# A change to a kernel

A Trainium2 kernel in raw Bass. Each change is traced through the code before it is run; then its result is given, and at the end why.

## The inputs

The reference program's inputs, by name, type and shape:

~~~text
x: float32 [64, 64, 1024]
cond_128: float32 [64, 128]
fside_S_0: float32 [64]
L0_cond_weight: float32 [64, 16, 9]
L0_cond_c_weight: float32 [64, 128]
L0_ffn_kernel: float32 [1024, 1024]
L0_ffn_bias: float32 [1024]
~~~

## The kernel

This version passes the check below. Lines that stand in the diff are not repeated here, as marked.

~~~python
from contextlib import ExitStack
import concourse.bass as bass
from concourse import mybir
ALU = mybir.AluOpType
ACT = mybir.ActivationFunctionType
F32 = mybir.dt.float32
F32R = mybir.dt.float32r
BF16 = mybir.dt.bfloat16
I16 = mybir.dt.int16
AX_X = mybir.AxisListType.X
P = 128
N, C, L = 64, 64, 1024
GROUPS, TAPS, C_DIM = 4, 9, 128
CG = C // GROUPS
Q = P // CG
BLOCKS = L // Q
WIN = BLOCKS + 1
PAD = TAPS // 2
NS = P // CG
TILES = N // NS * GROUPS
F = 1024
HALF = 512
NH = HALF // BLOCKS
JH = HALF // P
TINY = 2.0 ** -126
# ... lines 26 to 33 stand in the diff
            return ctx.enter_context(nc.sbuf_tensor(name, shape, dt))
        def ps(name, shape, dt=F32):
            return ctx.enter_context(nc.psum_tensor(name, shape, dt))
        def sem(name):
            return ctx.enter_context(nc.semaphore(name))
        ident = sb("ident", [P, P], F32)
        ident_b = sb("ident_b", [P, P], BF16)
        ones = sb("ones", [P, P], F32)
        mask = sb("mask", [P, NS], F32)
        same = sb("same", [P, CG], F32)
        same_b = sb("same_b", [P, Q, CG], F32)
        warm = sb("warm", [P, 2], F32)
        select = sb("select", [P, N], F32R)
        w_raw = sb("w_raw", [P, 2, Q, GROUPS, CG], F32)
        w_hi = sb("w_hi", [P, 2, GROUPS, Q, CG], F32R)
        w_lo = sb("w_lo", [P, 2, GROUPS, Q, CG], F32R)
# ... lines 50 to 67 stand in the diff
        b_int = sb("b_int", [P, F], I16)
        bq = sb("bq", [P, F], F32)
        xwin = sb("xwin", [P, XWIN, NS * WIN], F32)
        x_hi = sb("x_hi", [P, XSPLIT, NS, WIN], F32R)
        x_lo = sb("x_lo", [P, XSPLIT, NS, WIN], F32R)
        col_max = sb("col_max", [P, 2, NS, Q], F32)
        scale8 = sb("scale8", [P, 2, NS], F32)
        inv8 = sb("inv8", [P, 2, NS], F32)
        picked = sb("picked", [P, 2, NS], F32)
        row_scale = sb("row_scale", [P, RSRING], F32)
        a_int = sb("a_int", [P, 2, NS * BLOCKS], I16)
        a_t = sb("a_t", [P, LEVELS, Q, NS, CG], BF16)
        y = sb("y", [P, YRING, F], F32)
        y_max = sb("y_max", [P, 2], F32)
        y_scale = sb("y_scale", [P, 2], F32)
# ... lines 83 to 89 stand in the diff
        spread_ps = small_ps[:, 0:NS * Q]
        cmax_ps = small_ps[:, NS * Q:NS * Q + NS]
        rmax_ps = small_ps[:, NS * Q + NS:NS * Q + 2 * NS]
# ... lines 93 to 103 stand in the diff
            "a_made", "dense_made0", "dense_made1", "scaled0", "scaled1", "biased0", "biased1",
# ... lines 105 to 111 stand in the diff
        def wait(eng, name, value):
            if value > 0:
                eng.wait_ge(s[name] if isinstance(name, str) else name, value)
        def there(t):
            return 0 <= t < TILES
        def half(h):
# ... lines 118 to 130 stand in the diff
            for ch in range(2):
# ... lines 132 to 142 stand in the diff
            for k in range(1, TILES + TAIL + 1):
                if XWIN <= k + XWIN - 1 < TILES:
                    load_xwin(k + XWIN - 1)
                t = k - TAIL
                if there(t):
                    at = t % ORING
                    sp.wait_ge(summed[at], nth(t, ORING))
                    sp.dma_start(out[t], o_sb[:, at, :]).then_inc(stored[at], 16)
            for at in range(ORING):
                sp.wait_ge(stored[at], 16 * (TILES // ORING))
        @block.gpsimd
        def _(pool):
            pool.memset(ones[:], 1.0).then_inc(s["ones_made"], 1)
            pool.wait_ge(s["ones_made"], 1)
# ... lines 157 to 163 stand in the diff
                at = t % XSPLIT
                pool.tensor_tensor(x_lo[:, at].rearrange("p n b -> p (n b)"),
# ... lines 166 to 178 stand in the diff
                at = t % YRING
                pool.tensor_tensor(y[:, at, half(h)], y[:, at, half(h)], bq[:, half(h)],
                                   ALU.add).then_inc(s[f"biased{h}"], 1)
            def add_x(t):
# ... lines 183 to 195 stand in the diff
                if there(k - TAIL):
                    add_x(k - TAIL)
        @block.scalar
# ... lines 199 to 208 stand in the diff
                         ).then_inc(s["w_hi_made"], 1)
            def round_x(t):
                wait(act, xwin_in[t % XWIN], nth(t, XWIN))
                wait(act, "conv_made", t - XSPLIT + 1)
# ... lines 213 to 241 stand in the diff
                               ).then_inc(s["b_rounded"], 1)
                act.wait_ge(s["b_rounded"], 1)
                act.activation(bq[:], b_int[:], ACT.Copy, scale=b_stat[:, 1:2]
                               ).then_inc(s["b_made"], 1)
            def take_levels(t):
                wait(act, "a_turned", t + 1)
                wait(act, "dense_made0", t - LEVELS + 1)
                wait(act, "dense_made1", t - LEVELS + 1)
                act.copy(a_t[:, t % LEVELS].rearrange("b q j o -> b j q o"),
                         turn_ps[:].rearrange("b j (q o) -> b j q o", q=Q)
                         ).then_inc(s["a_made"], 1)
            def quantise(t):
                at, o_at = t % 2, t % ORING
                wait(act, "y_inv_made", t + 1)
                wait(act, "y_dequantised", t - 1)
                act.activation(y_int[:, at], y[:, t % YRING, :], ACT.Copy,
                               scale=y_inv[:, at:at + 1]).then_inc(s["y_rounded"], 1)
                if t >= ORING:
                    act.wait_ge(stored[o_at], nth(t - ORING, ORING))
                wait(act, "y_rounded", t + 1)
# ... lines 262 to 285 stand in the diff
        @block.tensor
# ... lines 287 to 293 stand in the diff
                wait(pe, "a_rounded", t - 1)
                wait(pe, "hi_made", t + 1)
                for hs in range(2):
                    ns = slice(n0 + hs * NH, n0 + (hs + 1) * NH)
                    mm = pe.matmul(
                        conv_ps[:, at, hs, :].rearrange("p (n b) -> p n b", n=NH),
                        ctx2[:, g].rearrange("k q o -> k (q o)"),
                        select[:, ns].unsqueeze(2).to_broadcast([P, NH, BLOCKS]),
                        start=True, stop=False, skip_group_check=True)
                for x, w in ((x_hi, w_hi), (x_hi, w_lo), (x_lo, w_hi)):
                    if x is x_lo:
                        wait(pe, "lo_made", t + 1)
                    for ch in range(2):
                        for hs in range(2):
                            mm = pe.matmul(
                                conv_ps[:, at, hs, :].rearrange("p (n b) -> p n b", n=NH),
                                w[:, ch, g].rearrange("p q o -> p (q o)"),
                                x[:, x_at, hs * NH:(hs + 1) * NH, ch:ch + BLOCKS],
                                start=False, stop=False, skip_group_check=True)
                mm.then_inc(s["conv_made"], 1)
            def spread_max(t):
                wait(pe, "col_max_masked", t + 1)
                if t == 0:
                    pe.wait_ge(s["same_b_made"], 1)
                pe.matmul(spread_ps, same_b[:].rearrange("p q o -> p (q o)"),
                          col_max[:, t % 2].rearrange("p n q -> p (n q)"),
                          start=True, stop=True).then_inc(s["max_spread"], 1)
            def turn_levels(t):
                wait(pe, "a_rounded", t + 1)
                wait(pe, "a_made", t)
                for j in range(NS):
                    mm = pe.transpose(turn_ps[:, j, :].bitcast(BF16),
                                      a_int[:, t % 2, j * BLOCKS:(j + 1) * BLOCKS].bitcast(BF16),
                                      ident_b[:])
                mm.then_inc(s["a_turned"], 1)
            def dense(t, h):
# ... lines 330 to 383 stand in the diff
                              ).then_inc(s["same_made"], 1)
# ... lines 385 to 439 stand in the diff
                                  apply_absolute_value=True).then_inc(s["b_max_made"], 1)
                dve.wait_ge(s["b_max_made"], 1)
                dve.tensor_scalar(b_stat[:, 1:2], b_stat[:, 0:1], 1.0 / 32767, TINY, ALU.mult,
                                  ALU.max).then_inc(s["b_scale_made"], 1)
                dve.wait_ge(s["b_scale_made"], 1)
                dve.reciprocal(b_stat[:, 2:3], b_stat[:, 1:2]).then_inc(s["b_inv_made"], 1)
            def scale_half(t, h):
                wait(dve, f"dense_made{h}", t + 1)
                wait(dve, "y_rounded", t - YRING + 1)
                dve.scalar_tensor_tensor(out=y[:, t % YRING, half(h)], in0=dense_ps[:, h, :],
                                         scalar=row_scale[:, t % RSRING:t % RSRING + 1],
                                         in1=k_scale_b[:, half(h)],
                                         op0=ALU.mult, op1=ALU.mult).then_inc(s[f"scaled{h}"], 1)
            def column_max(t):
                wait(dve, "conv_made", t + 1)
                dve.tensor_reduce(cmax_ps,
                                  conv_ps[:, t % 2].rearrange("p h (n b) -> p (h n) b", b=BLOCKS),
                                  AX_X, ALU.max, apply_absolute_value=True
                                  ).then_inc(s["col_max_made"], 1)
                wait(dve, "col_max_made", t + 1)
                wait(dve, "max_spread", t - 1)
                if t == 0:
                    dve.wait_ge(s["mask_made"], 1)
                dve.tensor_tensor(col_max[:, t % 2], cmax_ps.unsqueeze(2).to_broadcast([P, NS, Q]),
                                  mask[:].unsqueeze(1).to_broadcast([P, NS, Q]), ALU.mult
                                  ).then_inc(s["col_max_masked"], 1)
            def levels(t):
                at, r_at = t % 2, t % RSRING
                wait(dve, "max_spread", t + 1)
                dve.tensor_reduce(rmax_ps, spread_ps.rearrange("p (n q) -> p n q", q=Q),
                                  AX_X, ALU.max).then_inc(s["row_max_made"], 1)
                wait(dve, "row_max_made", t + 1)
                dve.tensor_scalar(scale8[:, at], rmax_ps, 1.0 / 127, TINY, ALU.mult,
                                  ALU.max).then_inc(s["scale_made"], 1)
                wait(dve, "scaled1", t - RSRING + 1)
                dve.tensor_tensor_reduce(out=picked[:, at], in0=rmax_ps, in1=mask[:],
                                         scale=1.0 / 127, scalar=0.0, op0=ALU.mult, op1=ALU.add,
                                         accum_out=row_scale[:, r_at:r_at + 1]
                                         ).then_inc(s["picked_made"], 1)
                wait(dve, "scale_made", t + 1)
                dve.reciprocal(inv8[:, at], scale8[:, at]).then_inc(s["inv_made"], 1)
                wait(dve, "inv_made", t + 1)
                wait(dve, "a_turned", t - 1)
                dve.tensor_tensor(a_int[:, at].rearrange("p (n b) -> p n b", b=BLOCKS),
                                  conv_ps[:, at].rearrange("p h (n b) -> p (h n) b", b=BLOCKS),
                                  inv8[:, at].unsqueeze(2).to_broadcast([P, NS, BLOCKS]), ALU.mult
                                  ).then_inc(s["a_rounded"], 1)
            def out_scale(t):
                at = slice(t % 2, t % 2 + 1)
                wait(dve, "biased0", t + 1)
                wait(dve, "biased1", t + 1)
                dve.tensor_reduce(y_max[:, at], y[:, t % YRING, :], AX_X, ALU.max,
                                  apply_absolute_value=True).then_inc(s["y_max_made"], 1)
                wait(dve, "y_max_made", t + 1)
                wait(dve, "y_dequantised", t - 1)
                dve.tensor_scalar(y_scale[:, at], y_max[:, at], 1.0 / 127, TINY, ALU.mult,
# ... lines 496 to 507 stand in the diff
                    scale_half(k - LAG[0], 0)
                if there(k):
# ... lines 510 to 519 stand in the diff
    import numpy as np
    import concourse.bacc as bacc
    from concourse.bass_utils import run_bass_kernel_spmd
    x = np.asarray(x).reshape(N // NS, NS, GROUPS, CG, L)
    padded = np.pad(x, ((0, 0),) * 4 + ((PAD, PAD),))
    windows = padded.reshape(N // NS, NS, GROUPS, CG, WIN, Q)[..., ::-1].transpose(0, 2, 5, 3, 1, 4)
    taps = np.asarray(L0_cond_weight).reshape(GROUPS, CG, CG, TAPS)[..., ::-1].transpose(2, 3, 0, 1)
# ... lines 527 to 532 stand in the diff
        "taps": toeplitz.reshape(2, P, Q * C),
# ... lines 534 to 540 stand in the diff
    nc = bacc.Bacc("TRN2", target_bir_lowering=False, num_devices=1)
    args = [nc.dram_tensor(k, v.shape, mybir.dt.from_np(v.dtype), kind="ExternalInput").ap()
            for k, v in arrays.items()]
    out = nc.dram_tensor("out", (TILES, P, F), F32, kind="ExternalOutput").ap()
    build(nc, *args, out)
    got = run_bass_kernel_spmd(nc, [arrays], core_ids=[0]).results[0]["out"]
    return np.ascontiguousarray(got.reshape(N // NS, GROUPS, NS, CG, F).transpose(0, 2, 1, 3, 4)
                                ).reshape(N, C, F)
~~~

## The check

Each version is built for the chip and then run in the instruction-level simulator with its race detector on. The run must end, and the outputs must be finite and agree with the reference within bounds. A version can fail by a data race, a semaphore race, a deadlock, NaN or inf, wrong values, a read of memory that it has not written, or a refusal by the build. The simulator fills memory that was never written with NaN and refuses most reads of bytes that still belong to an earlier tile.

## Change 1, to the kernel above

~~~diff
--- before.py
+++ after.py
@@ -26,8 +26,9 @@
 LAG = (2, 4)
 TAIL = LAG[1] + 1
 XWIN, XSPLIT, LEVELS, YRING, ORING, RSRING = 4, 3, 6, 5, 4, 8
-POOL_K = (2, 5, 7)
-DVE_K = (0, 1, 3, 4, 6)
+KB = F // P
+K_INT = 4
+ACT_K = (1, 3, 5, 7)
 def build(nc, xw, xr, wt, cond_t, cw_t, cond_bias, ker, bias, out):
     with ExitStack() as ctx:
         def sb(name, shape, dt):
@@ -50,18 +51,15 @@
         condt = sb("condt", [C_DIM, N], F32)
         cond2 = sb("cond2", [C_DIM, 2, N], F32)
         cwt = sb("cwt", [C_DIM, C], F32)
-        cbias = sb("cbias", [P, C], F32)
-        ctx_f = sb("ctx_f", [P, C], F32)
+        cbias = sb("cbias", [1, C], F32)
         ctx_r = sb("ctx_r", [P, C], F32R)
         ctx2 = sb("ctx2", [P, GROUPS, Q, CG], F32R)
-        k_raw = sb("k_raw", [P, Q, F], F32)
-        k_max = sb("k_max", [P, F], F32)
-        k_maxt = sb("k_maxt", [P, 2 * JH], F32)
-        k_scale = sb("k_scale", [P, 2 * JH], F32)
-        k_inv = sb("k_inv", [P, 2 * JH], F32)
+        k_raw = sb("k_raw", [P, KB, Q * P], F32)
+        k_max = sb("k_max", [P, KB], F32)
+        k_scale = sb("k_scale", [P, KB], F32)
+        k_inv = sb("k_inv", [P, KB], F32)
+        k_int = sb("k_int", [P, K_INT, Q * P], I16)
         k_scale_b = sb("k_scale_b", [P, F], F32)
-        k_inv_b = sb("k_inv_b", [P, F], F32)
-        k_int = sb("k_int", [P, Q, HALF], I16)
         kq = sb("kq", [P, Q, F], BF16)
         b_row = sb("b_row", [P, F], F32)
         b_stat = sb("b_stat", [P, 4], F32)
@@ -83,7 +81,6 @@
         y_inv = sb("y_inv", [P, 2], F32)
         y_int = sb("y_int", [P, 2, F], I16)
         o_sb = sb("o_sb", [P, ORING, F], F32)
-        k_abs = o_sb[:].rearrange("p r (h f) -> p (r h) f", f=HALF)
         conv_ps = ps("conv_ps", [P, 2, 2, HALF])
         dense_ps = ps("dense_ps", [P, 2, HALF])
         small_ps = ps("small_ps", [P, HALF])
@@ -93,11 +90,10 @@
         turn_ps = ps("turn_ps", [P, NS, P], I16)
         s = {name: sem(name) for name in (
             "cond_in", "b_in", "ones_made", "ident_made", "ident_b_made", "warm_made",
-            "mask_made", "same_made", "same_b_made", "k_max_cleared", "select_made", "cond_made", "ctx_mm",
-            "ctx_sum", "ctx_rounded", "ctx_made", "w_hi_made", "w_made",
-            "k_abs_made", "k_max_made", "k_turned", "k_maxt_made", "k_scale_made", "k_inv_made",
-            "k_inv_spread", "k_inv_copied", "k_scale_spread", "k_scale_copied", "k_rounded_dve",
-            "k_rounded_pool", "k_rounded_act", "k_made", "b_max_made", "b_scale_made", "b_inv_made",
+            "mask_made", "same_made", "same_b_made", "select_made", "cond_made", "ctx_mm",
+            "ctx_rounded", "ctx_made", "w_hi_made", "w_lo_made",
+            "k_max_made", "k_scale_made", "k_inv_made", "k_rounded_dve", "k_rounded_act",
+            "k_turned", "k_taken", "b_max_made", "b_scale_made", "b_inv_made",
             "b_rounded", "b_made",
             "hi_made", "lo_made", "conv_made", "col_max_made", "col_max_masked",
             "max_spread", "row_max_made", "scale_made", "picked_made", "inv_made", "a_rounded", "a_turned",
@@ -105,7 +101,7 @@
             "y_max_made", "y_scale_made", "y_inv_made", "y_rounded", "y_dequantised")}
         w_in = [sem(f"w_in{i}") for i in range(2)]
         xwin_in = [sem(f"xwin_in{i}") for i in range(XWIN)]
-        k_in = [sem(f"k_in{i}") for i in range(4)]
+        k_in = [sem(f"k_in{i}") for i in range(KB // 2)]
         summed = [sem(f"summed{i}") for i in range(ORING)]
         stored = [sem(f"stored{i}") for i in range(ORING)]
         block = ctx.enter_context(nc.Block())
@@ -118,13 +114,17 @@
             return slice(h * HALF, (h + 1) * HALF)
         def nth(t, ring):
             return 16 * (t // ring + 1)
-        k_rows = ker.rearrange("(b q) f -> b q f", q=Q)
+        def k_bank(user):
+            return dense_ps[:, user % 2, :]
+        K_USERS = (0, 1, 2, 3, "scale0", 4, 5, 6, 7, "scale1")
+        def k_taken_of(what):
+            return K_USERS.index(what) + 1 if what in K_USERS else 0
         @block.sync
         def _(sp):
-            def load_k(h, part):
-                qs = slice(part * Q // 2, (part + 1) * Q // 2)
-                sp.dma_start(k_raw[:, qs, half(h)], k_rows[:, qs, half(h)]
-                             ).then_inc(k_in[2 * h + part], 16)
+            def load_k(pair):
+                sp.dma_start(k_raw[:, 2 * pair:2 * pair + 2, :],
+                             ker[2 * pair:2 * pair + 2].rearrange("f p d -> p f d")
+                             ).then_inc(k_in[pair], 16)
             def load_xwin(t):
                 wait(sp, "lo_made", t - XWIN + 1)
                 sp.dma_start(xwin[:, t % XWIN, :], xw[t]).then_inc(xwin_in[t % XWIN], 16)
@@ -132,11 +132,11 @@
                 sp.dma_start(w_raw[:, ch].rearrange("p q g o -> p (q g o)"), wt[ch]
                              ).then_inc(w_in[ch], 16)
             load_xwin(0)
-            load_k(0, 0)
-            load_k(0, 1)
+            load_k(0)
+            load_k(1)
             load_xwin(1)
-            load_k(1, 0)
-            load_k(1, 1)
+            load_k(2)
+            load_k(3)
             load_xwin(2)
             sp.dma_start(b_row[:], bias.partition_broadcast(P)).then_inc(s["b_in"], 16)
             load_xwin(3)
@@ -157,7 +157,11 @@
             pool.affine_select(out=ident[:], in_=ones[:], compare_op=ALU.is_equal, fill=0.0,
                                base=0, pattern=[[-1, P]], channel_multiplier=1
                                ).then_inc(s["ident_made"], 1)
-            pool.memset(k_max[:], 0.0).then_inc(s["k_max_cleared"], 1)
+            def split_w(ch):
+                pool.wait_ge(s["w_hi_made"], ch + 1)
+                pool.tensor_tensor(w_lo[:, ch], w_raw[:, ch].rearrange("p q g o -> p g q o"),
+                                   w_hi[:, ch].bitcast(F32), ALU.subtract
+                                   ).then_inc(s["w_lo_made"], 1)
             def split(t):
                 wait(pool, "hi_made", t + 1)
                 wait(pool, "conv_made", t - XSPLIT + 1)
@@ -166,13 +170,6 @@
                                    xwin[:, t % XWIN, :],
                                    x_hi[:, at].bitcast(F32).rearrange("p n b -> p (n b)"),
                                    ALU.subtract).then_inc(s["lo_made"], 1)
-            def k_divide(h):
-                pool.wait_ge(s["k_inv_copied"], h + 1)
-                for q in POOL_K:
-                    wait(pool, "k_made", Q * h)
-                    pool.tensor_tensor(k_raw[:, q, half(h)], k_raw[:, q, half(h)],
-                                       k_inv_b[:, half(h)], ALU.mult
-                                       ).then_inc(s["k_rounded_pool"], 1)
             def add_bias(t, h):
                 wait(pool, "b_made", 1)
                 wait(pool, f"scaled{h}", t + 1)
@@ -183,13 +180,13 @@
                 wait(pool, "y_dequantised", t + 1)
                 at = t % ORING
                 pool.dma_start(o_sb[:, at, :], xr[t], accum_op=ALU.add).then_inc(summed[at], 16)
+            for ch in range(2):
+                split_w(ch)
             for t in range(2):
                 split(t)
             for k in range(TILES + TAIL + 1):
                 if there(k + 2):
                     split(k + 2)
-                if k < 2:
-                    k_divide(k)
                 for h in range(2):
                     if there(k - LAG[h]):
                         add_bias(k - LAG[h], h)
@@ -199,10 +196,18 @@
         def _(act):
             act.dma_start(condt[:], cond_t).then_inc(s["cond_in"], 16)
             act.dma_start(cwt[:], cw_t).then_inc(s["cond_in"], 16)
-            act.dma_start(cbias[:], cond_bias.partition_broadcast(P)).then_inc(s["cond_in"], 16)
+            act.dma_start(cbias[:], cond_bias.unsqueeze(0)).then_inc(s["cond_in"], 16)
             act.wait_ge(s["ones_made"], 1)
             act.activation(warm[:], ones[:, 0:2], ACT.Copy, scale=ones[:, 2:3]
                            ).then_inc(s["warm_made"], 1)
+            act.wait_ge(s["ident_made"], 1)
+            act.copy(ident_b[:], ident[:]).then_inc(s["ident_b_made"], 1)
+            for part in range(2):
+                rows = slice(part * N, (part + 1) * N)
+                act.copy(select[rows, :], ident[rows, rows]).then_inc(s["select_made"], 1)
+            act.wait_ge(s["cond_in"], 48)
+            act.copy(cond2[:], condt[:].unsqueeze(1).to_broadcast([C_DIM, 2, N])
+                     ).then_inc(s["cond_made"], 1)
             for ch in range(2):
                 act.wait_ge(w_in[ch], 16)
                 act.copy(w_hi[:, ch], w_raw[:, ch].rearrange("p q g o -> p g q o")
@@ -213,29 +218,20 @@
                 wait(act, "lo_made", t - XSPLIT + 1)
                 act.copy(x_hi[:, t % XSPLIT].rearrange("p n b -> p (n b)"),
                          xwin[:, t % XWIN, :]).then_inc(s["hi_made"], 1)
-            def k_magnitudes(h, part):
-                act.wait_ge(k_in[2 * h + part], 16)
-                for pair in range(part * Q // 4, (part + 1) * Q // 4):
-                    wait(act, "k_max_made", (h - 1) * Q + 2 * pair + 2)
-                    act.activation(k_abs[:, 2 * pair:2 * pair + 2, :],
-                                   k_raw[:, 2 * pair:2 * pair + 2, half(h)], ACT.Abs
-                                   ).then_inc(s["k_abs_made"], 1)
-            def k_copy(h):
-                act.wait_ge(s["k_inv_spread"], h + 1)
-                act.copy(k_inv_b[:, half(h)], dense_ps[:, h, :]).then_inc(s["k_inv_copied"], 1)
-                act.wait_ge(s["k_scale_spread"], h + 1)
-                act.copy(k_scale_b[:, half(h)], dense_ps[:, h, :]
-                         ).then_inc(s["k_scale_copied"], 1)
-            def k_cast(h, part):
-                for q in range(part * Q // 2, (part + 1) * Q // 2):
-                    if q in POOL_K:
-                        nth_k = h * len(POOL_K) + POOL_K.index(q) + 1
-                        act.wait_ge(s["k_rounded_pool"], nth_k)
-                        act.copy(k_int[:, q], k_raw[:, q, half(h)]).then_inc(s["k_rounded_act"], 1)
-                        act.wait_ge(s["k_rounded_act"], nth_k)
-                    else:
-                        act.wait_ge(s["k_rounded_dve"], h * len(DVE_K) + DVE_K.index(q) + 1)
-                    act.copy(kq[:, q, half(h)], k_int[:, q]).then_inc(s["k_made"], 1)
+            def k_round(fb):
+                act.wait_ge(s["k_inv_made"], fb // 2 + 1)
+                wait(act, "k_taken", k_taken_of(fb - K_INT))
+                act.activation(k_int[:, fb % K_INT], k_raw[:, fb, :], ACT.Copy,
+                               scale=k_inv[:, fb:fb + 1]).then_inc(s["k_rounded_act"], 1)
+            def k_take(user):
+                act.wait_ge(s["k_turned"], user + 1)
+                what = K_USERS[user]
+                if what in ("scale0", "scale1"):
+                    ins = act.copy(k_scale_b[:, half(int(what[-1]))], k_bank(user))
+                else:
+                    ins = act.copy(kq[:, :, what * P:(what + 1) * P],
+                                   k_bank(user).bitcast(I16).rearrange("b (q f) -> b q f", q=Q))
+                ins.then_inc(s["k_taken"], 1)
             def bias_levels():
                 act.wait_ge(s["b_inv_made"], 1)
                 act.activation(b_int[:], b_row[:], ACT.Copy, scale=b_stat[:, 2:3]
@@ -262,24 +258,26 @@
                 act.activation(o_sb[:, o_at, :], y_int[:, at], ACT.Copy,
                                scale=y_scale[:, at:at + 1]).then_inc(s["y_dequantised"], 1)
             round_x(0)
-            k_magnitudes(0, 0)
-            k_magnitudes(0, 1)
+            k_round(1)
+            k_take(0)
+            k_take(1)
             round_x(1)
+            k_round(3)
+            k_take(2)
+            k_take(3)
+            k_take(4)
             for k in range(TILES + TAIL):
                 if there(k - 1):
                     take_levels(k - 1)
                 if there(k + 2):
                     round_x(k + 2)
-                if k == 0:
-                    k_magnitudes(1, 0)
                 if k < 2:
-                    k_copy(k)
-                    k_cast(k, 0)
-                if k == 0:
-                    k_magnitudes(1, 1)
-                if k < 2:
-                    k_cast(k, 1)
-                if k == 1:
+                    k_round(5 + 2 * k)
+                    k_take(5 + 2 * k)
+                    k_take(6 + 2 * k)
+                if k == 2:
+                    k_take(9)
+                if k == 2:
                     bias_levels()
                 if there(k - TAIL):
                     quantise(k - TAIL)
@@ -287,7 +285,9 @@
         def _(pe):
             pe.wait_ge(s["cond_made"], 1)
             pe.matmul(small_ps[:, 0:C], cond2[:].rearrange("d p n -> d (p n)"), cwt[:],
-                      start=True, stop=True).then_inc(s["ctx_mm"], 1)
+                      start=True, stop=False)
+            pe.matmul(small_ps[:, 0:C], ones[0:1, :], cbias[:], start=False, stop=True
+                      ).then_inc(s["ctx_mm"], 1)
             def conv(t):
                 at, g, n0 = t % 2, t % GROUPS, t // GROUPS * NS
                 x_at = t % XSPLIT
@@ -330,54 +330,62 @@
                 wait(pe, "a_made", t + 1)
                 wait(pe, f"scaled{h}", t)
                 if t == 0:
-                    pe.wait_ge(s["k_made"], Q * (h + 1))
-                    pe.wait_ge(s["k_scale_copied"], h + 1)
+                    pe.wait_ge(s["k_taken"], len(K_USERS) - 1 + h)
                 for q in range(Q):
                     mm = pe.matmul(dense_ps[:, h, :],
                                    a_t[:, t % LEVELS, q].rearrange("b j o -> b (j o)"),
                                    kq[:, q, half(h)], start=(q == 0), stop=(q == Q - 1))
                 mm.then_inc(s[f"dense_made{h}"], 1)
-            def k_turn(h):
-                pe.wait_ge(s["k_max_made"], Q * (h + 1))
-                for j in range(JH):
-                    mm = pe.transpose(dense_ps[:, h, j * P:(j + 1) * P],
-                                      k_max[:, h * HALF + j * P:h * HALF + (j + 1) * P], ident[:])
-                mm.then_inc(s["k_turned"], 1)
-            def k_spread(h):
-                for src, ready, done in ((k_inv, "k_inv_made", "k_inv_spread"),
-                                         (k_scale, "k_inv_copied", "k_scale_spread")):
-                    pe.wait_ge(s[ready], h + 1)
+            def k_turn(user):
+                wait(pe, "k_taken", user - 1)
+                what = K_USERS[user]
+                if what in ("scale0", "scale1"):
+                    h = int(what[-1])
+                    pe.wait_ge(s["k_inv_made"], 2 * (h + 1))
                     for j in range(JH):
                         f = h * JH + j
-                        mm = pe.matmul(dense_ps[:, h, j * P:(j + 1) * P],
-                                       src[:, f:f + 1].to_broadcast([P, P]), ident[:],
+                        mm = pe.matmul(k_bank(user)[:, j * P:(j + 1) * P],
+                                       k_scale[:, f:f + 1].to_broadcast([P, P]), ident[:],
                                        start=True, stop=True)
-                    mm.then_inc(s[done], 1)
+                else:
+                    if what in ACT_K:
+                        pe.wait_ge(s["k_rounded_act"], ACT_K.index(what) + 1)
+                    else:
+                        pe.wait_ge(s["k_rounded_dve"], what // 2 + 1)
+                    for q in range(Q):
+                        mm = pe.transpose(
+                            k_bank(user).bitcast(BF16)[:, q * P:(q + 1) * P],
+                            k_int[:, what % K_INT, q * P:(q + 1) * P].bitcast(BF16), ident_b[:])
+                mm.then_inc(s["k_turned"], 1)
             pe.wait_ge(s["ident_b_made"], 1)
-            pe.wait_ge(s["w_made"], 1)
-            pe.wait_ge(s["ctx_made"], 1)
+            pe.wait_ge(s["w_lo_made"], 2)
+            pe.wait_ge(s["select_made"], 2)
+            pe.wait_ge(s["ctx_made"], 2)
             for k in range(TILES + LAG[1]):
                 if there(k):
                     conv(k)
+                if k == 0:
+                    for user in range(4):
+                        k_turn(user)
+                if k == 1:
+                    for user in range(4, 7):
+                        k_turn(user)
                 if there(k - 1):
                     turn_levels(k - 1)
+                if k == 2:
+                    k_turn(9)
                 if there(k - LAG[0]):
                     dense(k - LAG[0], 0)
-                if k < 2:
-                    k_turn(k)
                 if there(k):
                     spread_max(k)
-                if k < 2:
-                    k_spread(k)
+                if k == 1:
+                    for user in range(7, 9):
+                        k_turn(user)
                 if there(k - LAG[1]):
                     dense(k - LAG[1], 1)
         @block.vector
         def _(dve):
             dve.wait_ge(s["ident_made"], 1)
-            dve.tensor_copy(ident_b[:], ident[:]).then_inc(s["ident_b_made"], 1)
-            for part in range(2):
-                rows = slice(part * N, (part + 1) * N)
-                dve.tensor_copy(select[rows, :], ident[rows, rows]).then_inc(s["select_made"], 1)
             dve.tensor_reduce(mask[:], ident[:].rearrange("p (q o) -> p q o", q=Q), AX_X, ALU.add
                               ).then_inc(s["mask_made"], 1)
             dve.tensor_reduce(same[:], ident[:].rearrange("p (q o) -> p o q", q=Q), AX_X, ALU.add
@@ -385,55 +393,34 @@
             dve.wait_ge(s["same_made"], 1)
             dve.tensor_copy(same_b[:], same[:].unsqueeze(1).to_broadcast([P, Q, CG])
                             ).then_inc(s["same_b_made"], 1)
-            dve.wait_ge(s["cond_in"], 48)
-            dve.tensor_copy(cond2[:], condt[:].unsqueeze(1).to_broadcast([C_DIM, 2, N])
-                            ).then_inc(s["cond_made"], 1)
             dve.wait_ge(s["ctx_mm"], 1)
-            dve.tensor_tensor(ctx_f[:], small_ps[:, 0:C], cbias[:], ALU.add
-                              ).then_inc(s["ctx_sum"], 1)
-            dve.wait_ge(s["ctx_sum"], 1)
-            dve.tensor_copy(ctx_r[:], ctx_f[:]).then_inc(s["ctx_rounded"], 1)
+            dve.tensor_copy(ctx_r[:], small_ps[:, 0:C]).then_inc(s["ctx_rounded"], 1)
             dve.wait_ge(s["ctx_rounded"], 1)
             dve.tensor_copy(ctx2[0:N], ctx_r[0:N].bitcast(F32).rearrange("k (g o) -> k g o", g=GROUPS)
                             .unsqueeze(2).to_broadcast([N, GROUPS, Q, CG])
                             ).then_inc(s["ctx_made"], 1)
             dve.tensor_tensor(
                 ctx2[N:P],
-                ctx_f[N:P].rearrange("k (g o) -> k g o", g=GROUPS)
+                small_ps[N:P, 0:C].rearrange("k (g o) -> k g o", g=GROUPS)
                 .unsqueeze(2).to_broadcast([N, GROUPS, Q, CG]),
                 ctx_r[N:P].bitcast(F32).rearrange("k (g o) -> k g o", g=GROUPS)
                 .unsqueeze(2).to_broadcast([N, GROUPS, Q, CG]), ALU.subtract
                 ).then_inc(s["ctx_made"], 1)
-            dve.wait_ge(s["w_hi_made"], 2)
-            for ch in range(2):
-                ins = dve.tensor_tensor(w_lo[:, ch], w_raw[:, ch].rearrange("p q g o -> p g q o"),
-                                        w_hi[:, ch].bitcast(F32), ALU.subtract)
-            ins.then_inc(s["w_made"], 1)
-            def k_maxima(h):
-                if h == 0:
-                    dve.wait_ge(s["k_max_cleared"], 1)
-                for q in range(Q):
-                    dve.wait_ge(s["k_abs_made"], (h * Q + q) // 2 + 1)
-                    wait(dve, "k_max_made", Q * h + q)
-                    dve.tensor_tensor(k_max[:, half(h)], k_abs[:, q, :], k_max[:, half(h)],
-                                      ALU.max).then_inc(s["k_max_made"], 1)
-            def k_scales(h):
-                cols = slice(h * JH, (h + 1) * JH)
-                dve.wait_ge(s["k_turned"], h + 1)
-                dve.tensor_reduce(k_maxt[:, cols],
-                                  dense_ps[:, h, :].rearrange("p (j b) -> p j b", b=P),
-                                  AX_X, ALU.max).then_inc(s["k_maxt_made"], 1)
-                dve.wait_ge(s["k_maxt_made"], h + 1)
-                dve.tensor_scalar(k_scale[:, cols], k_maxt[:, cols], 1.0 / 127, TINY, ALU.mult,
+            def k_levels(pair):
+                fs = slice(2 * pair, 2 * pair + 2)
+                dve.wait_ge(k_in[pair], 16)
+                dve.tensor_reduce(k_max[:, fs], k_raw[:, fs, :], AX_X, ALU.max,
+                                  apply_absolute_value=True).then_inc(s["k_max_made"], 1)
+                dve.wait_ge(s["k_max_made"], pair + 1)
+                dve.tensor_scalar(k_scale[:, fs], k_max[:, fs], 1.0 / 127, TINY, ALU.mult,
                                   ALU.max).then_inc(s["k_scale_made"], 1)
-                dve.wait_ge(s["k_scale_made"], h + 1)
-                dve.reciprocal(k_inv[:, cols], k_scale[:, cols]).then_inc(s["k_inv_made"], 1)
-            def k_round(h):
-                dve.wait_ge(s["k_inv_copied"], h + 1)
-                wait(dve, "k_made", Q * h)
-                for q in DVE_K:
-                    dve.tensor_tensor(k_int[:, q], k_raw[:, q, half(h)], k_inv_b[:, half(h)],
-                                      ALU.mult).then_inc(s["k_rounded_dve"], 1)
+                dve.wait_ge(s["k_scale_made"], pair + 1)
+                dve.reciprocal(k_inv[:, fs], k_scale[:, fs]).then_inc(s["k_inv_made"], 1)
+                dve.wait_ge(s["k_inv_made"], pair + 1)
+                fb = 2 * pair
+                wait(dve, "k_taken", k_taken_of(fb - K_INT))
+                dve.tensor_scalar(k_int[:, fb % K_INT], k_raw[:, fb, :], k_inv[:, fb:fb + 1], None,
+                                  ALU.mult).then_inc(s["k_rounded_dve"], 1)
             def bias_scale():
                 dve.wait_ge(s["b_in"], 16)
                 dve.tensor_reduce(b_stat[:, 0:1], b_row[:], AX_X, ALU.max,
@@ -496,12 +483,13 @@
                                   ALU.max).then_inc(s["y_scale_made"], 1)
                 wait(dve, "y_scale_made", t + 1)
                 dve.reciprocal(y_inv[:, at], y_scale[:, at]).then_inc(s["y_inv_made"], 1)
-            k_maxima(0)
+            k_levels(0)
+            k_levels(1)
             for k in range(TILES + TAIL):
                 if there(k):
                     column_max(k)
                 if k < 2:
-                    k_scales(k)
+                    k_levels(2 + k)
                 if there(k - TAIL):
                     out_scale(k - TAIL)
                 if there(k - LAG[0]):
@@ -510,10 +498,6 @@
                     levels(k)
                 if there(k - LAG[1]):
                     scale_half(k - LAG[1], 1)
-                if k < 2:
-                    k_round(k)
-                if k == 0:
-                    k_maxima(1)
                 if k == 1:
                     bias_scale()
 def kernel(x, cond_128, fside_S_0, L0_cond_weight, L0_cond_c_weight, L0_ffn_kernel, L0_ffn_bias):
@@ -527,6 +511,7 @@
     taps = np.pad(taps.reshape(CG, TAPS, C), ((0, 0), (Q - 1, Q - 1), (0, 0)))
     toeplitz = np.stack([np.stack([taps[:, Q * (1 - ch) + u:Q * (1 - ch) + u + Q]
                                    for u in range(Q)]) for ch in range(2)])
+    turned = np.asarray(L0_ffn_kernel).reshape(P, Q, KB, P).transpose(2, 3, 1, 0)
     arrays = {
         "x_windows": windows.reshape(TILES, P, NS * WIN),
         "x_rows": x.transpose(0, 2, 1, 3, 4).reshape(TILES, P, L),
@@ -534,7 +519,7 @@
         "cond_t": np.asarray(cond_128).T,
         "c_weight_t": np.asarray(L0_cond_c_weight).T,
         "cond_bias": np.asarray(fside_S_0),
-        "ffn_kernel": np.asarray(L0_ffn_kernel),
+        "ffn_kernel": turned.reshape(KB, P, Q * P),
         "ffn_bias": np.asarray(L0_ffn_bias),
     }
     arrays = {k: np.ascontiguousarray(v) for k, v in arrays.items()}
~~~

### Trace

1. The hunks, in diff order.
- Constants: `KB` = 8, `K_INT` = 4, `ACT_K` = (1,3,5,7) replace `POOL_K`/`DVE_K`.
- SBUF: `cbias` becomes [1,C]. `k_raw` is [P,8,1024], `k_max/k_scale/k_inv` are [P,8], `k_int` is [P,4,1024]. `ctx_f`, `k_maxt`, `k_inv_b` and the `k_abs` alias go.
- Semaphores: `k_taken`, `w_lo_made` and a reused `k_turned` come in; `k_in` is counted per pair.
- Helpers: `k_bank`, `K_USERS`, `k_taken_of`.
- sync: `load_k(pair)`.
- gpsimd: `split_w` added, `k_divide` and the clear removed.
- scalar: `ident_b`, `select` and `cond2` moved here; `k_round`, `k_take`; `bias_levels` moves to k=2.
- tensor: a two-matmul context, new `k_turn`, changed prelude waits and places.
- vector: context without `ctx_f`, `k_levels`, the rest of kernel preparation removed.
- Host: the ffn kernel is delivered turned.

2. Space. `k_raw` stays 32 KiB and `k_int` stays 8 KiB per partition (4·1024·2 against 8·512·2). `k_max` drops from 4 KiB to 32 bytes, and `k_inv_b` goes. SBUF use shrinks and no PSUM tensor is added.

3. Host layout. The reshape `(P, Q, KB, P).transpose(2, 3, 1, 0)` gives [fb, f, q, b]. So `k_raw[f, fb, q*128+b]` holds row b·8+q, column fb·128+f. The reduce over the last axis of `k_raw[:, fs, :]` is then one maximum per output column over all 1024 rows. The transpose of slice q yields out[b, q·128+f], and `"b (q f) -> b q f"` puts it into `kq[:, :, what*P:(what+1)*P]`. The dense operand keeps its former meaning.

4. Scale spreading. `k_scale[:, f:f+1].to_broadcast([P, P])` as the stationary operand against `ident` gives out[m,n] = scale[n]. For h=0, f runs 0..3; for h=1, 4..7. Each fills 128 columns of a 512-column bank, and `half(h)` of `k_scale_b` receives them. Values agree with their columns.

5. Context preparation. Does the tensor engine read `ones` or `cbias` early? ACT waits `ones_made`, `ident_made` and `cond_in` 48 before producing `cond2`, and PE waits `cond_made`. The three DMAs total exactly 48, so all have landed. The first matmul has start=True, the second start=False, both over `small_ps[:, 0:C]`; the second has K=1 and adds cbias[o] on all 128 rows. Its completion increments `ctx_mm`. PE matmuls complete in program order, so that one increment covers both.

6. Context consumers. DVE rounds PSUM to `ctx_r`, waits `ctx_rounded`, then writes both halves of `ctx2`. The lower part is PSUM minus rounded value on partitions 64..127: one PSUM input and one SBUF input, so the two-PSUM-input restriction does not apply. Can `spread_max(0)` overwrite `small_ps[:, 0:64]` too soon? PE first waits `ctx_made` 2, after both reads. It closes there.

7. Weights. Pool waits `w_hi_made` ch+1; ACT made that after `w_in[ch]`. Pool reads `w_raw` and `w_hi`, both SBUF, shapes [128,4,8,16], and writes `w_lo`. PE waits `w_lo_made` 2, which also covers both `w_hi` halves. `ident_b_made` and `select_made` 2 cover the moved copies. DVE waits `ident_made` for its own reads of `ident`.

8. DVE kernel levels. Pair 0 waits `k_in[0]`, reduces into columns 0:2, waits `k_max_made` 1, scales, waits `k_scale_made` 1, takes the reciprocal, waits `k_inv_made` 1, then rounds block 0. The same-engine read-after-write hazard of a [P,1] scalar, which the Trainium skill's VectorE page describes, is met by `dve.wait_ge(s["k_inv_made"], pair + 1)`. Pair 3 waits 4 and rounds block 6 into slot 2. ACT's scale reads in `k_round` wait `k_inv_made` fb//2+1: 1, 2, 3, 4 for blocks 1, 3, 5, 7.

9. Is a `k_int` slot overwritten before its transpose? Users are 0:0, 1:1, 2:2, 3:3, 4:scale0, 5:4, 6:5, 7:6, 8:7, 9:scale1. Block 4 waits `k_taken` 1, block 5 waits 2, block 6 waits 3, block 7 waits 4. Each taken block implies that its transposes finished. For blocks 0..3 the argument is negative, not in the tuple, so the wait is 0 and skipped. PE's readiness waits are `k_rounded_dve` 1, 2, 3, 4 for 0, 2, 4, 6 and `k_rounded_act` 1..4 for 1, 3, 5, 7. Every count matches its producer order.

10. Banks. User u uses bank u%2 and waits `k_taken` u-1, so user u-2, its last occupant, is taken. User 2 waits 1; user 9 waits 8, which covers user 7. `dense(0, 0)` waits 9, covering user 8 in bank 0, all blocks, and scale0. It runs after `k_turn(9)`, which is in bank 1. `dense(0, 1)` waits 10. ACT reads one bank while PE writes the other, so the PSUM page's rule by bank × quadrant is satisfied.

11. Legality of the transposes. A bank is 2048 bytes = 1024 bf16; eight outputs of 128 start at 0, 256, ..., 1792 bytes. They are even in length and 4-byte aligned, so the paired-word behaviour of 2-byte transposes lands each element properly. ACT reads int16 from PSUM, legal at element alignment. Negative int16 bits can look like bf16 NaN. Does that spoil the data? A PE transpose writes the input dtype uncast, `turn_levels` moves its int16 levels with the same operation in a version that passes, and the result is read back as I16. The size-changing `.bitcast(BF16)` on contiguous 512 floats gives the needed 1024; its builder support is not shown by another printed line, a small remaining uncertainty.

12. Deadlock before the loop. DVE does pairs 0 and 1 without `k_taken`. ACT does round_x(0), k_round(1), takes 0,1, round_x(1), k_round(3), takes 2,3,4. PE k=0 does conv(0), users 0..3, spread_max(0). conv(0) needs hi 1 and lo 1, from round_x(0) and Pool split(0). User 2 needs taken 1, user 3 taken 2 and `k_rounded_act` 2: available. ACT's take 4 needs PE k=1 after conv(1), which needs hi/lo 2: round_x(1) precedes takes 2..4. spread_max(0) needs DVE column_max(0), after pairs 0 and 1. No cycle.

13. PE k=1. Users 4,5,6: user 5 needs `k_rounded_dve` 3, from DVE k=0 before levels(0); user 6 needs taken 5 and k_round(5), in ACT k=0 before take 5. Then turn_levels(0) needs levels(0), whose `max_spread` 1 is past. spread_max(1) needs column_max(1). Users 7 and 8 need DVE k_levels(3), after column_max(1), and ACT k_round(7), after take_levels(0) and round_x(3). Those need `a_turned` 1, `conv_made` 1 and `lo_made` 1: past. Take 6 needs user 6, which PE issues before turn_levels(0). Closed.

14. PE k=2 and on. conv(2) needs split(2), Pool k=0, fed by round_x(2). turn_levels(1) needs levels(1). User 9 needs taken 8 and `k_inv_made` 4. dense(0,0) needs taken 9 from ACT k=1. ACT take 9 follows take_levels(1) and round_x(4), satisfied by `a_turned` 2, `conv_made` 2 and `lo_made` 2. bias_levels uses DVE's k=1 `b_inv_made`; Pool's add_bias(0,0) waits `b_made`. A middle trip, t=20, and the last, t=31, have no kernel-preparation waits left.

15. Removed waits. Dropping `k_abs` also removes the early use of `o_sb`; quantise becomes its first writer. `k_scale_b` is read by `scale_half` only after `dense_made0`/`dense_made1`, whose first dense waited 9 or 10. Each producer count, `k_taken` included, comes from a single engine; `k_in` has one DMA per semaphore.

16. Weighing. No fault was found. The riskiest access is the reuse of the dense banks as transpose and scale staging, closed by `wait(pe, "k_taken", user - 1)` and by `pe.wait_ge(s["k_taken"], len(K_USERS) - 1 + h)`. The residual risk is a builder objection to the widened view. The version is expected to pass.

Verdict before the run: it passes the check (chance of passing: 88 in 100).

### Result

The version passed the check. It also gave the right result on a Trainium2 chip.

## Why change 1 passed

A near version failed with a data race:

~~~text
RaceCondition: Single-core race (core 0)
READ(ctx2) without proper synchronization with prior op WRITE(ctx2) which is DVE instruction #6, but this READ is only synchronized with DVE instructions through #5.
Prior Instruction I-2695 : DVE TensorTensor out=[dt.float32r@ctx2_set+32768:[[512, 64], [1, 512]]] in=[dt.float32@small_ps_set+32768:[[512, 64], [16, 4], [0, 8], [1, 16]], dt.float32@ctx_r_set+4096:[[64, 64], [16, 4], [0, 8], [1, 16]]] op=AluOpType.subtract  update:S[ctx_made]++1
[cut]
~~~

From that version to this one:

~~~diff
--- before.py
+++ after.py
@@ -360,5 +360,6 @@
             pe.wait_ge(s["ident_b_made"], 1)
             pe.wait_ge(s["w_lo_made"], 2)
-            pe.wait_ge(s["ctx_made"], 1)
+            pe.wait_ge(s["select_made"], 2)
+            pe.wait_ge(s["ctx_made"], 2)
             for k in range(TILES + LAG[1]):
                 if there(k):
~~~

The easiest break was the tensor engine's first read of `ctx2`. DVE fills it in two instructions, rows `ctx2[0:N]` and then `ctx2[N:P]`, and each increments `ctx_made`; `conv(0)` contracts all 128 rows.

In the kernel before the change, `pe.wait_ge(s["ctx_made"], 1)` was enough because `w_made` came from DVE after both writes. Change 1 moves the `w_lo` subtraction to Pool under `w_lo_made`, so that cover goes. `pe.wait_ge(s["ctx_made"], 2)` restores the order.

The near version still waits for 1. Its message names DVE instruction #6, the subtract that updates `ctx_made`, and says the READ is ordered only through #5. Counting DVE instructions gives `mask`, `same`, `same_b`, `ctx_r`, `ctx2[0:N]`, `ctx2[N:P]`: the sixth is the second write. The reader is cut from the message; it is likely the matmul on `ctx2[:, g]` in `conv(0)`.

The rule comes from the code and message: where nothing else orders the reader after that write, as `w_made` did before the change, a wait must reach the count of the last write that is read. The added `select_made` wait is likely not what cured this race; `select` precedes `w_hi` on ACT, and `w_lo_made` 2 follows both `w_hi_made` increments. Either wait alone: not run.

The trace in hindsight. The forecast was right. Step 6 recorded `ctx_made` 2 but used it only for `small_ps` being overwritten; it did not name the read of `ctx2` by `conv(0)`, nor that moving `w_lo` off DVE removed the old cover. Step 15, on removed waits, also omits `w_made`. The decisive access was thus passed over, though the wait was recorded, and step 16 ranked the dense banks riskiest.

Recounted and holding: `cond_in` 48, slots waiting `k_taken` 1 to 4, `k_taken` 9 and 10 for the two dense halves, eight 256-byte transposes per 2048-byte bank, last tile 31. 

Step 11 left the widened `.bitcast(BF16)` open; the build accepted it, and the chip result was right.

To carry over. When a change moves a producer to another engine, check which waits on its old semaphore also ordered earlier writes of the old engine, and raise the remaining waits to the count of the last write read, as with `ctx_made` 2 once `w_made` is gone.
